# Hand-synchronised three-stage decoder layer (windowed attention, retention-style cross attention, dense plus expert feed-forward) in raw Bass over five engine streams

A Trainium2 kernel in raw Bass, reviewed for correctness before it was run.

## The reference

~~~python
import numpy as np
import jax
import jax.numpy as jnp
def _softmax(x, axis=-1):
    return jax.nn.softmax(x, axis=axis)
def _gelu(x):
    return jax.nn.gelu(x, approximate=True)
def _silu(x):
    return jax.nn.silu(x)
def _sigmoid(x):
    return jax.nn.sigmoid(x)
def _layernorm(x, axis=-1, eps=1e-05):
    m = jnp.mean(x, axis=axis, keepdims=True)
    v = jnp.var(x, axis=axis, keepdims=True)
    return (x - m) / jnp.sqrt(v + eps)
def _scatter_add(tgt, idx, src, axis=0):
    return tgt.at[idx].add(src)
def _segment_sum(src, seg, n):
    return jax.ops.segment_sum(src, seg, n)
kernel_name = 'mk_decoder_preln_d1_seqx_r8_b1c0e4'
def setup_inputs(seed: int=0):
    np.random.seed(seed)
    _w = jnp.asarray
    def _rec_inputs():
        import jax
        import jax.numpy as jnp
        _rk = jax.random.key(seed)
        x = 7.22e-05 + 1 * jax.random.normal(jax.random.fold_in(_rk, 1), (16, 128, 256), jnp.float32)
        _lenS = 128 - jax.random.randint(jax.random.fold_in(_rk, 7), (16,), 0, max(1, 128 // 4) + 1, jnp.int32)
        _lenS2 = 128 - jax.random.randint(jax.random.fold_in(_rk, 8), (16,), 0, max(1, 128 // 4) + 1, jnp.int32)
        _ctx_2048P = jax.random.normal(jax.random.fold_in(_rk, 11), (16, 16, 256), jnp.float32)
        _ctx_2048c = jax.random.dirichlet(jax.random.fold_in(_rk, 511), 0.3 * jnp.ones((16,), jnp.float32), (16, 128))
        _ctx_2048t = jnp.einsum('bsk,bkd->bsd', _ctx_2048c, _ctx_2048P)
        _ctx_2048t = _ctx_2048t * jax.lax.rsqrt(jnp.mean(jnp.square(_ctx_2048t)) + 1e-12) * 0.953939
        ctx_2048 = 4.13588e-05 + 0.999923 * (_ctx_2048t + 0.3 * jax.random.normal(jax.random.fold_in(_rk, 611), (16, 128, 256), jnp.float32))
        return (x, ctx_2048)
    x, ctx_2048 = _rec_inputs()
    def _L0_attn_setup():
        import jax, jax.numpy as jnp
        import numpy as np
        D_MODEL = 256
        N_HEADS = 16
        D_HEAD = D_MODEL // N_HEADS
        WINDOW = 64
        SCALE = D_HEAD ** (-0.5)
        key = jax.random.key(seed)
        ks = jax.random.split(key, 5)
        B, S = (2, 512)
        x = jax.random.normal(ks[0], (B, S, D_MODEL), dtype=jnp.float32)
        W_qkv = jax.random.normal(ks[1], (D_MODEL, 3 * D_MODEL), dtype=jnp.float32) * D_MODEL ** (-0.5)
        b_qkv = jax.random.normal(ks[2], (3 * D_MODEL,), dtype=jnp.float32) * 0.02
        W_out = jax.random.normal(ks[3], (D_MODEL, D_MODEL), dtype=jnp.float32) * D_MODEL ** (-0.5)
        b_out = jax.random.normal(ks[4], (D_MODEL,), dtype=jnp.float32) * 0.02
        return {'x': x, 'W_qkv': W_qkv, 'b_qkv': b_qkv, 'W_out': W_out, 'b_out': b_out}
    _L0_attn_all = _L0_attn_setup()
    _L0_attn_in = {k: v for k, v in _L0_attn_all.items() if k in ('W_qkv', 'b_qkv', 'W_out', 'b_out')}
    del _L0_attn_all
    def _L0_xattn_setup():
        import jax, jax.numpy as jnp
        import numpy as np
        B, S, DIM, HD = (4, 128, 256, 128)
        H = DIM // HD
        GN_EPS = 0.001
        def _decay_masks(n_heads, seq_len):
            gam = 1.0 - 2.0 ** (-5.0 - jnp.arange(n_heads, dtype=jnp.float32))
            idx = jnp.arange(seq_len, dtype=jnp.float32)
            expo = idx[None, :] - idx[:, None]
            D = jnp.where(expo[None, :, :] <= 0, gam[:, None, None] ** expo[None, :, :], 0.0)
            return D / jnp.sqrt(D.sum(axis=-1))[:, None, :]
        key = jax.random.key(seed)
        ks = jax.random.split(key, 8)
        x = jax.random.normal(ks[0], (B, S, DIM), dtype=jnp.float32)
        k = jax.random.normal(ks[1], (B, S, DIM), dtype=jnp.float32)
        v = jax.random.normal(ks[2], (B, S, DIM), dtype=jnp.float32)
        Wh = jax.random.normal(ks[3], (H, HD, HD), dtype=jnp.float32) / np.sqrt(HD)
        wg_w = jax.random.normal(ks[4], (DIM, DIM), dtype=jnp.float32) / np.sqrt(DIM)
        wo_w = jax.random.normal(ks[5], (DIM, DIM), dtype=jnp.float32) / np.sqrt(DIM)
        gn_gamma = jnp.ones((DIM,), dtype=jnp.float32)
        gn_beta = jnp.zeros((DIM,), dtype=jnp.float32)
        return {'x': x, 'k': k, 'v': v, 'Wh': Wh, 'wg_w': wg_w, 'wo_w': wo_w, 'gn_gamma': gn_gamma, 'gn_beta': gn_beta}
    _L0_xattn_all = _L0_xattn_setup()
    _L0_xattn_in = {k: v for k, v in _L0_xattn_all.items() if k in ('Wh', 'wg_w', 'wo_w', 'gn_gamma', 'gn_beta')}
    del _L0_xattn_all
    def _L0_ffn_setup():
        import jax, jax.numpy as jnp
        import numpy as np
        DIM = 256
        N_EXPERTS = 8
        TOP_K = 2
        key = jax.random.key(seed)
        ks = jax.random.split(key, 5)
        x = jax.random.normal(ks[0], (4, 512, DIM), dtype=jnp.float32)
        W_up = jax.random.normal(ks[1], (DIM, DIM), dtype=jnp.float32) * (1.0 / np.sqrt(DIM))
        W_down = jax.random.normal(ks[2], (DIM, DIM), dtype=jnp.float32) * (1.0 / np.sqrt(DIM))
        W_gate = jax.random.normal(ks[3], (N_EXPERTS, DIM), dtype=jnp.float32) * (1.0 / np.sqrt(DIM))
        W_expert = jax.random.normal(ks[4], (DIM, DIM), dtype=jnp.float32) * (1.0 / np.sqrt(DIM))
        return {'x': x, 'W_up': W_up, 'W_down': W_down, 'W_gate': W_gate, 'W_expert': W_expert}
    _L0_ffn_all = _L0_ffn_setup()
    _L0_ffn_in = {k: v for k, v in _L0_ffn_all.items() if k in ('W_up', 'W_down', 'W_gate', 'W_expert')}
    del _L0_ffn_all
    return {'x': x, 'ctx_2048': ctx_2048, 'L0_attn_W_qkv': _L0_attn_in['W_qkv'], 'L0_attn_b_qkv': _L0_attn_in['b_qkv'], 'L0_attn_W_out': _L0_attn_in['W_out'], 'L0_attn_b_out': _L0_attn_in['b_out'], 'L0_xattn_Wh': _L0_xattn_in['Wh'], 'L0_xattn_wg_w': _L0_xattn_in['wg_w'], 'L0_xattn_wo_w': _L0_xattn_in['wo_w'], 'L0_xattn_gn_gamma': _L0_xattn_in['gn_gamma'], 'L0_xattn_gn_beta': _L0_xattn_in['gn_beta'], 'L0_ffn_W_up': _L0_ffn_in['W_up'], 'L0_ffn_W_down': _L0_ffn_in['W_down'], 'L0_ffn_W_gate': _L0_ffn_in['W_gate'], 'L0_ffn_W_expert': _L0_ffn_in['W_expert']}
def reference(x, ctx_2048, L0_attn_W_qkv, L0_attn_b_qkv, L0_attn_W_out, L0_attn_b_out, L0_xattn_Wh, L0_xattn_wg_w, L0_xattn_wo_w, L0_xattn_gn_gamma, L0_xattn_gn_beta, L0_ffn_W_up, L0_ffn_W_down, L0_ffn_W_gate, L0_ffn_W_expert):
    import jax
    import jax.numpy as jnp
    def _L0_attn_ref(x, W_qkv, b_qkv, W_out, b_out):
        import jax, jax.numpy as jnp
        import numpy as np
        D_MODEL = 256
        N_HEADS = 16
        D_HEAD = D_MODEL // N_HEADS
        WINDOW = 64
        SCALE = D_HEAD ** (-0.5)
        B, S, D = x.shape
        nb = S // WINDOW
        qkv = x @ W_qkv + b_qkv
        q, k, v = jnp.split(qkv, 3, axis=-1)
        def to_blocks(t):
            return t.reshape(B, nb, WINDOW, N_HEADS, D_HEAD).transpose(0, 3, 1, 2, 4)
        q, k, v = (to_blocks(q), to_blocks(k), to_blocks(v))
        scores = jnp.einsum('bhnqd,bhnkd->bhnqk', q, k) * SCALE
        causal = jnp.tril(jnp.ones((WINDOW, WINDOW), dtype=bool))
        scores = jnp.where(causal, scores, -jnp.inf)
        attn = jax.nn.softmax(scores, axis=-1)
        out = jnp.einsum('bhnqk,bhnkd->bhnqd', attn, v)
        out = out.transpose(0, 2, 3, 1, 4).reshape(B, S, D)
        return out @ W_out + b_out
    def _L0_xattn_ref(x, k, v, Wh, wg_w, wo_w, gn_gamma, gn_beta):
        import jax, jax.numpy as jnp
        import numpy as np
        B, S, DIM, HD = (4, 128, 256, 128)
        H = DIM // HD
        GN_EPS = 0.001
        def _decay_masks(n_heads, seq_len):
            gam = 1.0 - 2.0 ** (-5.0 - jnp.arange(n_heads, dtype=jnp.float32))
            idx = jnp.arange(seq_len, dtype=jnp.float32)
            expo = idx[None, :] - idx[:, None]
            D = jnp.where(expo[None, :, :] <= 0, gam[:, None, None] ** expo[None, :, :], 0.0)
            return D / jnp.sqrt(D.sum(axis=-1))[:, None, :]
        b, s, dim = x.shape
        h, hd, _ = Wh.shape
        xh = x.reshape(b, s, h, hd)
        kh = k.reshape(b, s, h, hd)
        vh = v.reshape(b, s, h, hd)
        Q = jnp.einsum('bshd,hde->bshe', xh, Wh)
        K = jnp.einsum('bshd,hde->bshe', kh, Wh)
        V = jnp.einsum('bshd,hde->bshe', vh, Wh)
        scores = jnp.einsum('bshe,bthe->bhst', Q, K) / jnp.sqrt(jnp.float32(hd))
        Dn = _decay_masks(h, s)
        masked = scores * Dn[None, :, :, :]
        A = jnp.maximum(jnp.abs(masked.sum(axis=0)), 1.0)
        O = jnp.einsum('hst,bthe->bshe', A, V).reshape(b, s, dim)
        mu = O.mean(axis=-1, keepdims=True)
        var = O.var(axis=-1, keepdims=True)
        Y = (O - mu) / jnp.sqrt(var + GN_EPS) * gn_gamma + gn_beta
        W = jax.nn.relu(x @ wg_w)
        return W * Y @ wo_w
    def _L0_ffn_ref(x, W_up, W_down, W_gate, W_expert):
        import jax, jax.numpy as jnp
        import numpy as np
        DIM = 256
        N_EXPERTS = 8
        TOP_K = 2
        logits = jnp.einsum('bsd,ed->bse', x, W_gate)
        routing_weights, selected_experts = jax.lax.top_k(logits, TOP_K)
        shared_out = jnp.einsum('bsd,od->bso', jax.nn.relu(jnp.einsum('bsd,od->bso', x, W_up)), W_down)
        rw = jax.nn.softmax(routing_weights, axis=-1)
        expert_out = jnp.einsum('bsd,do->bso', x, W_expert)
        moe_out = jnp.sum(rw, axis=-1, keepdims=True) * expert_out
        return shared_out + moe_out
    x = x + _L0_attn_ref(_layernorm(x, axis=-1), L0_attn_W_qkv, L0_attn_b_qkv, L0_attn_W_out, L0_attn_b_out)
    x = x + _L0_xattn_ref(_layernorm(x, axis=-1), ctx_2048, ctx_2048, L0_xattn_Wh, L0_xattn_wg_w, L0_xattn_wo_w, L0_xattn_gn_gamma, L0_xattn_gn_beta)
    x = x + _L0_ffn_ref(_layernorm(x, axis=-1), L0_ffn_W_up, L0_ffn_W_down, L0_ffn_W_gate, L0_ffn_W_expert)
    return x
_drawn_inputs = setup_inputs
def setup_inputs(seed=0):
    import zlib
    import numpy as np
    out = dict(_drawn_inputs(seed))
    spreads = {'L0_xattn_gn_gamma': (1.0, 0.2), 'L0_xattn_gn_beta': (0.0, 0.1)}
    factors = {'L0_attn_b_out': 3.044, 'L0_ffn_W_gate': 8.0}
    for name, (base, spread) in spreads.items():
        noise = np.random.default_rng([zlib.crc32(name.encode()), seed]).standard_normal(out[name].shape)
        drawn = base * np.exp(spread * noise) if base else spread * noise
        out[name] = jnp.asarray(drawn.astype(out[name].dtype))
    for name, factor in factors.items():
        out[name] = (out[name] * factor).astype(out[name].dtype)
    return out
~~~

## The kernel

A first version; none has passed the check yet.

The kernel runs the whole pre-norm decoder layer with x resident in SBUF, in eight chunks of two sequences. A first loop software-pipelines windowed attention of chunk i with the cross-attention projections of chunk i-1, summing the cross scores over the whole batch in `c_bank`. A second loop computes the retention output, gated projection and feed-forward, overlapping adjacent chunks. Every cross-engine dependency is a counted semaphore, and all eight PSUM banks are named and reused by hand.

~~~python
from contextlib import ExitStack
import concourse.bass as bass
from concourse import mybir
ALU = mybir.AluOpType
ACT = mybir.ActivationFunctionType
F32 = mybir.dt.float32
BF16 = mybir.dt.bfloat16
AX_X = mybir.AxisListType.X
P = 128
LN_EPS = 1e-5
GN_EPS = 1e-3
WINDOW = 64
HEADS = 16
DH = 16
ATT_SCALE = float(DH) ** -0.5
def kernel_body(nc, x, ctx_in, w_qkv, b_qk, b_v, w_out, b_out, wh, wg, wo, gamma, beta,
                              w_up, w_down, w_gate, w_expert, ident_in, mask_sel_in, mask_in, decay_in, out):
    B, S, D = x.shape
    KT = D // P
    TPC = 2
    NC = B // TPC
    TOK = TPC * P
    NW = S // WINDOW
    HPH = HEADS // KT
    PAIRS = HEADS // 2
    VW = DH + 1
    E = w_gate.shape[0]
    assert S == P and D == 2 * P and NW == 2
    with ExitStack() as ctx:
        def sb(name, shape, dt=F32):
            return ctx.enter_context(nc.sbuf_tensor(name, shape, dt))
        def pb(name):
            return ctx.enter_context(nc.psum_tensor(name, [P, 512], F32))
        def sem(name):
            return ctx.enter_context(nc.semaphore(name))
        x_all = sb("x_all", [P, NC, TPC * D])
        v_all = sb("v_all", [P, KT, NC, TOK])
        wT_all = sb("wT_all", [P, KT, NC, TOK])
        wqkv_sb = sb("wqkv_sb", [P, KT, 3 * D])
        wout_sb = sb("wout_sb", [P, KT, D])
        wh_sb = sb("wh_sb", [P, KT, P])
        whT_sb = sb("whT_sb", [P, KT, P])
        gram_sb = sb("gram_sb", [P, KT, P])
        wg_sb = sb("wg_sb", [P, KT, D])
        wo_sb = sb("wo_sb", [P, KT, D])
        wup_sb = sb("wup_sb", [P, KT, D])
        wdn_sb = sb("wdn_sb", [P, KT, D])
        wgate_sb = sb("wgate_sb", [E, D])
        wupT_sb = sb("wupT_sb", [P, KT, D])
        wdnT_sb = sb("wdnT_sb", [P, KT, D])
        wex_sb = sb("wex_sb", [P, KT, D + E])
        bqk_sb = sb("bqk_sb", [P, 2 * KT])
        bv_sb = sb("bv_sb", [P, D])
        bout_sb = sb("bout_sb", [P, D])
        gb_sb = sb("gb_sb", [P, 2 * KT])
        ident = sb("ident", [P, P])
        mask_sel = sb("mask_sel", [P, P], BF16)
        mask = sb("mask", [P, WINDOW], BF16)
        decay = sb("decay", [P, KT, P])
        zeros = sb("zeros", [P, 2 * P], BF16)
        minus_half, ln_eps, gn_eps = (sb(n, [P, TPC]) for n in ("minus_half", "ln_eps", "gn_eps"))
        hn = sb("hn", [P, TPC, D])
        ctx_sb = sb("ctx_sb", [P, TPC, D])
        hT = sb("hT", [P, KT, TOK])
        kT = sb("kT", [P, KT, TOK])
        qT = sb("qT", [P, KT, TOK])
        k_heads = sb("k_heads", [P, KT, HPH, TOK])
        v_pairs = sb("v_pairs", [P, TPC, NW, PAIRS, 2, VW])
        probs = [sb(f"probs{n}", [P, HPH, WINDOW]) for n in range(2)]
        probsT = [sb(f"probsT{n}", [P, 512]) for n in range(2)]
        rowmax = sb("rowmax", [P, 2, HPH])
        rsum = sb("rsum", [P, TPC, HEADS])
        att = sb("att", [P, TPC, D])
        attT = sb("attT", [P, KT, TOK])
        x1n = sb("x1n", [P, TPC, D])
        x1nT = sb("x1nT", [P, KT, TOK])
        qpT = sb("qpT", [P, KT, TOK])
        ctxT = sb("ctxT", [P, KT, TOK])
        bn1, bn2, bn3, bn4 = (sb(f"bn{n}", [P, TPC, 6]) for n in range(1, 5))
        mv1, mv2, mv3, mv4 = (sb(f"mv{n}", [P, TPC, 2]) for n in range(1, 5))
        ve1, ve2, ve3, ve4 = (sb(f"ve{n}", [P, TPC]) for n in range(1, 5))
        rs1, rs2, rs3, rs4 = (sb(f"rs{n}", [P, TPC]) for n in range(1, 5))
        dec = sb("dec", [P, KT * P])
        dabs = sb("dabs", [P, KT * P])
        aT = sb("aT", [P, KT, P])
        on = sb("on", [P, TPC, D])
        yT = sb("yT", [P, KT, TOK])
        zT = sb("zT", [P, KT, TOK])
        x2n = sb("x2n", [P, TPC, D])
        x2nT = sb("x2nT", [P, KT, TOK])
        uT = sb("uT", [P, KT, TOK])
        top = sb("top", [P, TPC, 8])
        ldiff = sb("ldiff", [P, TPC])
        esec = sb("esec", [P, TPC])
        eden = sb("eden", [P, TPC])
        einv = sb("einv", [P, TPC])
        rw = sb("rw", [P, TPC])
        s_bank = [pb("s_bank0"), pb("s_bank1")]
        t_bank = [pb("t_bank0"), pb("t_bank1")]
        o_bank = pb("o_bank")
        g_bank = [pb("g_bank0"), pb("g_bank1")]
        c_bank = pb("c_bank")
        ld_x0, ld_x, ld_ctx, ld_wqkv, ld_const, ld_w = map(
            sem, "ld_x0 ld_x ld_ctx ld_wqkv ld_const ld_w".split())
        pool_const = sem("pool_const")
        turned, turned_out = sem("turned"), sem("turned_out")
        hT_ps, k_ps, q_ps, v_ps, attT_ps, y_ps = map(sem, "hT_ps k_ps q_ps v_ps attT_ps y_ps".split())
        x1nT_ps, w_ps, qp_ps, ctxT_ps, vx_ps, sc_ps = map(sem, "x1nT_ps w_ps qp_ps ctxT_ps vx_ps sc_ps".split())
        s_ps, pT_ps, pv_ps = map(sem, "s_ps pT_ps pv_ps".split())
        hT_sb, k_sb, q_sb, v_sb, attT_sb, x1_sb = map(sem, "hT_sb k_sb q_sb v_sb attT_sb x1_sb".split())
        x1nT_sb, w_sb, qp_sb, ctxT_sb, vx_sb = map(sem, "x1nT_sb w_sb qp_sb ctxT_sb vx_sb".split())
        max_sb, sub_sb, exp_sb, pT_sb, rsum_sb, att_sb = map(sem, "max_sb sub_sb exp_sb pT_sb rsum_sb att_sb".split())
        kh_dma = sem("kh_dma")
        st1, ag1, pe1, ps1, hn_sb, xb_sb = map(sem, "st1 ag1 pe1 ps1 hn_sb xb_sb".split())
        st2, ag2, pe2, ps2, x1n_sb = map(sem, "st2 ag2 pe2 ps2 x1n_sb".split())
        st3, ag3, pe3, ps3, on_sb = map(sem, "st3 ag3 pe3 ps3 on_sb".split())
        st4, ag4, pe4, ps4, x2n_sb = map(sem, "st4 ag4 pe4 ps4 x2n_sb".split())
        dec_sb, abs_sb, aT_sb = map(sem, "dec_sb abs_sb aT_sb".split())
        o_ps, yT_ps, z_ps, x2nT_ps, up_ps, ex_ps, dn_ps = map(sem, "o_ps yT_ps z_ps x2nT_ps up_ps ex_ps dn_ps".split())
        yT_sb, zT_sb, x2_sb, x2nT_sb, uT_sb = map(sem, "yT_sb zT_sb x2_sb x2nT_sb uT_sb".split())
        top_sb, ld_sb, es_sb, ed_sb, ei_sb, rw_sb, acc_sb, out_sb = map(
            sem, "top_sb ld_sb es_sb ed_sb ei_sb rw_sb acc_sb out_sb".split())
        st_out = sem("st_out")
        x_dram = x.rearrange("(c t) s d -> s c t d", t=TPC)
        ctx_dram = ctx_in.rearrange("(c t) s d -> s c t d", t=TPC)
        out_dram = out.rearrange("(c t) s d -> s c t d", t=TPC)
        def tiles(ap):
            return ap.rearrange("p (t d) -> p t d", t=TPC)
        def halves(bank, n=512):
            return bank[:, 0:n].rearrange("p (k n) -> p k n", k=KT)
        def split(w):
            return w.rearrange("(k p) n -> p k n", p=P)
        UNITS = TPC * KT
        NK = KT * HPH
        LOADS_CONST = 6
        LOADS_W = 11
        block = ctx.enter_context(nc.Block())
        @block.sync
        def _(sp):
            sp.dma_start(tiles(x_all[:, 0, :]), x_dram[:, 0]).then_inc(ld_x0, 16)
            sp.dma_start(x_all[:, 1:NC, :].rearrange("p c (t d) -> p c t d", t=TPC), x_dram[:, 1:NC]).then_inc(ld_x, 16)
            sp.dma_start(ctx_sb[:, :, :], ctx_dram[:, 0]).then_inc(ld_ctx, 16)
            def spread_keys(c):
                sp.wait_ge(k_sb, c + 1)
                for k in range(KT):
                    for h in range(HPH):
                        rows = slice(DH * h, DH * h + DH)
                        sp.dma_start(k_heads[rows, k, h, :], kT[rows, k, :]).then_inc(kh_dma, 16)
            sp.wait_ge(pool_const, 1)
            spread_keys(0)
            with sp.Fori(1, NC) as c:
                spread_keys(c)
                sp.wait_ge(ctxT_ps, c)
                sp.dma_start(ctx_sb[:, :, :], ctx_dram[:, c]).then_inc(ld_ctx, 16)
            with sp.Fori(0, NC) as c:
                sp.wait_ge(out_sb, TPC * (c + 1))
                sp.dma_start(out_dram[:, c], tiles(x_all[:, c, :])).then_inc(st_out, 16)
            sp.wait_ge(st_out, 16 * NC)
        @block.gpsimd
        def _(pool):
            pool.memset(minus_half[:, :], -0.5)
            pool.memset(ln_eps[:, :], LN_EPS)
            pool.memset(gn_eps[:, :], GN_EPS)
            pool.memset(zeros[:, :], 0.0)
            pool.memset(k_heads[:, :, :, :], 0.0).then_inc(pool_const, 1)
            pool.memset(v_pairs[:, :, :, :, :, :], 0.0).then_inc(pool_const, 1)
            pool.wait_ge(pool_const, 2)
            for h in range(2):
                rows = slice(WINDOW * h, WINDOW * h + WINDOW)
                pool.memset(v_pairs[rows, :, :, :, h, DH:VW], 1.0).then_inc(pool_const, 1)
                pool.wait_ge(pool_const, 3 + h)
            def rsqrt(c, mv, ve, rs, ag, pe, ps, eps):
                pool.wait_ge(ag, TPC * (c + 1))
                pool.tensor_tensor(ve[:, :], mv[:, :, 1], eps[:, :], ALU.add).then_inc(pe, 1)
                pool.wait_ge(pe, c + 1)
                pool.tensor_tensor(rs[:, :], ve[:, :], minus_half[:, :], ALU.pow).then_inc(ps, 1)
            def add_bias(c):
                pool.wait_ge(hn_sb, TPC * (c + 1))
                for t in range(TPC):
                    xt = x_all[:, c, t * D:(t + 1) * D]
                    pool.tensor_tensor(xt, xt, bout_sb[:, :], ALU.add).then_inc(xb_sb, 1)
            rsqrt(0, mv1, ve1, rs1, ag1, pe1, ps1, ln_eps)
            pool.wait_ge(ld_w, LOADS_W * 16)
            add_bias(0)
            with pool.Fori(0, NC - 1) as i:
                rsqrt(i + 1, mv1, ve1, rs1, ag1, pe1, ps1, ln_eps)
                add_bias(i + 1)
                rsqrt(i, mv2, ve2, rs2, ag2, pe2, ps2, ln_eps)
            rsqrt(NC - 1, mv2, ve2, rs2, ag2, pe2, ps2, ln_eps)
            rsqrt(0, mv3, ve3, rs3, ag3, pe3, ps3, gn_eps)
            with pool.Fori(1, NC) as c:
                rsqrt(c, mv3, ve3, rs3, ag3, pe3, ps3, gn_eps)
                rsqrt(c - 1, mv4, ve4, rs4, ag4, pe4, ps4, ln_eps)
            rsqrt(NC - 1, mv4, ve4, rs4, ag4, pe4, ps4, ln_eps)
        @block.scalar
        def _(act):
            act.dma_start(ident[:, :], ident_in).then_inc(ld_const, 16)
            act.dma_start(wqkv_sb[:, :, :], split(w_qkv)).then_inc(ld_wqkv, 16)
            act.dma_start(bqk_sb[:, :], b_qk).then_inc(ld_const, 16)
            act.dma_start(bv_sb[:, :], b_v).then_inc(ld_const, 16)
            act.dma_start(mask_sel[:, :], mask_sel_in).then_inc(ld_const, 16)
            act.dma_start(mask[:, :], mask_in).then_inc(ld_const, 16)
            act.dma_start(decay[:, :, :], decay_in).then_inc(ld_const, 16)
            act.dma_start(gb_sb[:, 0:KT], gamma).then_inc(ld_w, 16)
            act.dma_start(wh_sb[:, :, :], wh.rearrange("h d e -> d h e")).then_inc(ld_w, 16)
            act.dma_start(wup_sb[:, :, :], split(w_up)).then_inc(ld_w, 16)
            act.dma_start(wdn_sb[:, :, :], split(w_down)).then_inc(ld_w, 16)
            act.dma_start(wgate_sb[:, :], w_gate).then_inc(ld_w, 16)
            act.dma_start(wout_sb[:, :, :], split(w_out)).then_inc(ld_w, 16)
            act.dma_start(bout_sb[:, :], b_out).then_inc(ld_w, 16)
            act.dma_start(wg_sb[:, :, :], split(wg)).then_inc(ld_w, 16)
            act.dma_start(wo_sb[:, :, :], split(wo)).then_inc(ld_w, 16)
            act.dma_start(wex_sb[:, :, 0:D], split(w_expert)).then_inc(ld_w, 16)
            act.dma_start(gb_sb[:, KT:2 * KT], beta).then_inc(ld_w, 16)
            def hT_out(c):
                act.wait_ge(hT_ps, c + 1)
                act.activation(hT[:, :, :], halves(g_bank[0]), ACT.Copy).then_inc(hT_sb, 1)
            def k_out(c, bank):
                act.wait_ge(k_ps, c + 1)
                for k in range(KT):
                    last = act.activation(kT[:, k, :], halves(bank)[:, k, :], ACT.Identity,
                                          bias=bqk_sb[:, KT + k:KT + k + 1])
                last.then_inc(k_sb, 1)
            def q_out(c, bank):
                act.wait_ge(q_ps, c + 1)
                for k in range(KT):
                    last = act.activation(qT[:, k, :], halves(bank)[:, k, :], ACT.Identity,
                                          bias=bqk_sb[:, k:k + 1])
                last.then_inc(q_sb, 1)
            def exps(i, u):
                act.wait_ge(sub_sb, UNITS * i + u + 1)
                p = probs[u % 2]
                act.activation(p[:, :, :], p[:, :, :], ACT.Exp, scale=ATT_SCALE).then_inc(exp_sb, 1)
            def probsT_out(i, u):
                act.wait_ge(pT_ps, UNITS * i + u + 1)
                act.activation(probsT[u % 2][:, :], t_bank[u % 2][:, :], ACT.Copy).then_inc(pT_sb, 1)
            def attention(i, first, last):
                exps(i, 0)
                if not first:
                    act.wait_ge(x1nT_ps, i)
                    act.activation(x1nT[:, :, :], halves(g_bank[1]), ACT.Copy).then_inc(x1nT_sb, 1)
                exps(i, 1)
                probsT_out(i, 0)
                exps(i, 2)
                probsT_out(i, 1)
                exps(i, 3)
                if not first:
                    act.wait_ge(w_ps, i)
                    act.activation(wT_all[:, :, i - 1, :], halves(g_bank[0]), ACT.Relu).then_inc(w_sb, 1)
                probsT_out(i, 2)
                if not first:
                    act.wait_ge(qp_ps, i)
                    act.activation(qpT[:, :, :], halves(g_bank[1]), ACT.Copy).then_inc(qp_sb, 1)
                probsT_out(i, 3)
                if not last:
                    hT_out(i + 1)
                act.wait_ge(ctxT_ps, i + 1)
                act.activation(ctxT[:, :, :], halves(g_bank[1]), ACT.Copy).then_inc(ctxT_sb, 1)
                if not last:
                    k_out(i + 1, g_bank[0])
                    q_out(i + 1, g_bank[1])
                act.wait_ge(attT_ps, i + 1)
                act.activation(attT[:, :, :], halves(g_bank[1]), ACT.Copy).then_inc(attT_sb, 1)
                act.wait_ge(vx_ps, i + 1)
                act.activation(v_all[:, :, i, :], halves(g_bank[1]), ACT.Copy).then_inc(vx_sb, 1)
            act.wait_ge(ld_const, 16 * LOADS_CONST)
            hT_out(0)
            k_out(0, g_bank[1])
            q_out(0, g_bank[0])
            for n, (dst, src) in enumerate((
                    (whT_sb[:, :, :], halves(g_bank[0], KT * P)),
                    (wupT_sb[:, :, :], halves(g_bank[1])),
                    (wdnT_sb[:, :, :], halves(g_bank[0])),
                    (wex_sb[:, :, D:D + E], halves(g_bank[1], KT * E)),
                    (gram_sb[:, :, :], halves(g_bank[0], KT * P)))):
                act.wait_ge(turned, n + 1)
                act.activation(dst, src, ACT.Copy).then_inc(turned_out, 1)
            attention(0, True, False)
            with act.Fori(1, NC - 1) as i:
                attention(i, False, False)
            attention(NC - 1, False, True)
            act.wait_ge(x1nT_ps, NC)
            act.activation(x1nT[:, :, :], halves(g_bank[1]), ACT.Copy).then_inc(x1nT_sb, 1)
            act.wait_ge(w_ps, NC)
            act.activation(wT_all[:, :, NC - 1, :], halves(g_bank[0]), ACT.Relu).then_inc(w_sb, 1)
            act.wait_ge(qp_ps, NC)
            act.activation(qpT[:, :, :], halves(g_bank[1]), ACT.Copy).then_inc(qp_sb, 1)
            act.wait_ge(ld_w, 16 * LOADS_W)
            def y_out(c):
                act.wait_ge(yT_ps, c + 1)
                for k in range(KT):
                    act.activation(yT[:, k, :], halves(t_bank[0])[:, k, :], ACT.Identity,
                                   scale=gb_sb[:, k:k + 1], bias=gb_sb[:, KT + k:KT + k + 1]).then_inc(yT_sb, 1)
            def second(c, head, tail):
                if head:
                    act.wait_ge(x2nT_ps, c)
                    act.activation(x2nT[:, :, :], halves(t_bank[1]), ACT.Copy).then_inc(x2nT_sb, 1)
                if tail:
                    y_out(c)
                if head:
                    act.wait_ge(up_ps, c)
                    act.activation(uT[:, :, :], halves(s_bank[0]), ACT.Relu).then_inc(uT_sb, 1)
                    act.wait_ge(ld_sb, c)
                    act.activation(esec[:, :], ldiff[:, :], ACT.Exp).then_inc(es_sb, 1)
            second(0, False, True)
            with act.Fori(1, NC) as c:
                second(c, True, True)
            second(NC, True, False)
        @block.vector
        def _(dve):
            def norm_stats(c, src, bn, mv, st, ag, source=None):
                dve.wait_ge(ld_x0, 16)
                if source is not None:
                    dve.wait_ge(source, c + 1)
                for t in range(TPC):
                    dve.bn_stats(bn[:, t, :], src(t)).then_inc(st, 1)
                dve.drain()
                for t in range(TPC):
                    dve.bn_aggr(mv[:, t, :], bn[:, t, :]).then_inc(ag, 1)
            def normalize(c, src, dst, mv, rs, ps, done):
                dve.wait_ge(ps, c + 1)
                for t in range(TPC):
                    dve.tensor_scalar(dst[:, t, :], src(t), mv[:, t, 0:1], rs[:, t:t + 1],
                                      ALU.subtract, ALU.mult).then_inc(done, 1)
            def x_tile(c):
                return lambda t: x_all[:, c, t * D:(t + 1) * D]
            def o_tile(t):
                return o_bank[:, t * D:(t + 1) * D]
            def soften(i, u, started):
                bank = s_bank[u % 2][:, :].rearrange("p (h k) -> p h k", h=HPH)
                dve.wait_ge(s_ps, UNITS * i + u + 1)
                dve.tensor_reduce(rowmax[:, u % 2, :], bank, AX_X, ALU.max).then_inc(max_sb, 1)
                dve.wait_ge(max_sb, UNITS * i + u + 1)
                if started or u >= 2:
                    dve.wait_ge(pT_ps, UNITS * i + u - 1)
                dve.tensor_tensor(probs[u % 2][:, :, :], bank,
                                  rowmax[:, u % 2, :].unsqueeze(2).broadcast_to([P, HPH, WINDOW]),
                                  ALU.subtract).then_inc(sub_sb, 1)
            def v_out(c, bank):
                dve.wait_ge(v_ps, c + 1)
                src = bank[:, :].rearrange("p (t j h d) -> p t j h d", t=TPC, h=2, d=DH)
                bias = bv_sb[:, :].rearrange("p (j h d) -> p j h d", h=2, d=DH)
                for w in range(NW):
                    for h in range(2):
                        wr = slice(WINDOW * w, WINDOW * w + WINDOW)
                        hr = slice(WINDOW * h, WINDOW * h + WINDOW)
                        last = dve.tensor_tensor(
                            v_pairs[hr, :, w, :, h, 0:DH], src[wr, :, :, h, :],
                            bias[wr, :, h, :].unsqueeze(1).broadcast_to([WINDOW, TPC, PAIRS, DH]), ALU.add)
                last.then_inc(v_sb, 1)
            def att_out(i, t):
                o = o_bank[:, 0:HEADS * VW].rearrange("p (h v) -> p h v", v=VW)
                dve.wait_ge(pv_ps, UNITS * i + KT * (t + 1))
                dve.reciprocal(rsum[:, t, :], o[:, :, DH]).then_inc(rsum_sb, 1)
                dve.wait_ge(rsum_sb, TPC * i + t + 1)
                dve.tensor_tensor(att[:, t, :].rearrange("p (h d) -> p h d", d=DH), o[:, :, 0:DH],
                                  rsum[:, t, :].unsqueeze(2).broadcast_to([P, HEADS, DH]),
                                  ALU.mult).then_inc(att_sb, 1)
            def x1_out(i):
                dve.wait_ge(y_ps, i + 1)
                dve.wait_ge(xb_sb, TPC * (i + 1))
                dve.tensor_tensor(x_all[:, i, :], g_bank[0][:, :], x_all[:, i, :], ALU.add).then_inc(x1_sb, 1)
                norm_stats(i, x_tile(i), bn2, mv2, st2, ag2, x1_sb)
                normalize(i, x_tile(i), x1n, mv2, rs2, ps2, x1n_sb)
            def attention(i, started, last):
                soften(i, 0, started)
                soften(i, 1, started)
                if not last:
                    norm_stats(i + 1, x_tile(i + 1), bn1, mv1, st1, ag1)
                soften(i, 2, started)
                soften(i, 3, started)
                if not last:
                    normalize(i + 1, x_tile(i + 1), hn, mv1, rs1, ps1, hn_sb)
                att_out(i, 0)
                att_out(i, 1)
                if not last:
                    v_out(i + 1, g_bank[0])
                x1_out(i)
            dve.wait_ge(ld_x0, 16)
            norm_stats(0, x_tile(0), bn1, mv1, st1, ag1)
            normalize(0, x_tile(0), hn, mv1, rs1, ps1, hn_sb)
            dve.wait_ge(ld_const, 16 * LOADS_CONST)
            dve.wait_ge(pool_const, 4)
            v_out(0, g_bank[1])
            dve.wait_ge(ld_x, 16)
            attention(0, False, False)
            with dve.Fori(1, NC - 1) as i:
                attention(i, True, False)
            attention(NC - 1, True, True)
            dve.wait_ge(sc_ps, NC)
            dve.tensor_tensor(dec[:, :], c_bank[:, 0:KT * P], decay[:, :, :].rearrange("p k n -> p (k n)"),
                              ALU.mult).then_inc(dec_sb, 1)
            dve.wait_ge(dec_sb, 1)
            dve.scalar_tensor_tensor(out=dabs[:, :], in0=dec[:, :], scalar=-1.0, in1=dec[:, :],
                                     op0=ALU.mult, op1=ALU.max).then_inc(abs_sb, 1)
            dve.wait_ge(abs_sb, 1)
            dve.tensor_scalar(aT[:, :, :].rearrange("p k n -> p (k n)"), dabs[:, :], 1.0, None,
                              ALU.max).then_inc(aT_sb, 1)
            def o_norm(c):
                norm_stats(c, o_tile, bn3, mv3, st3, ag3, o_ps)
                normalize(c, o_tile, on, mv3, rs3, ps3, on_sb)
            def gate(c):
                dve.wait_ge(yT_sb, KT * (c + 1))
                dve.tensor_tensor(zT[:, :, :], yT[:, :, :], wT_all[:, :, c, :], ALU.mult).then_inc(zT_sb, 1)
            def x2_out(c):
                dve.wait_ge(z_ps, c + 1)
                dve.tensor_tensor(x_all[:, c, :], g_bank[1][:, :], x_all[:, c, :], ALU.add).then_inc(x2_sb, 1)
                norm_stats(c, x_tile(c), bn4, mv4, st4, ag4, x2_sb)
                normalize(c, x_tile(c), x2n, mv4, rs4, ps4, x2n_sb)
            def finish(c):
                dve.wait_ge(ld_x0, 16)
                dve.wait_ge(ex_ps, c + 1)
                for t, bank in enumerate((s_bank[1], g_bank[0])):
                    dve.max(top[:, t, :], bank[:, D:D + E]).then_inc(top_sb, 1)
                dve.wait_ge(top_sb, TPC * (c + 1))
                dve.tensor_tensor(ldiff[:, :], top[:, :, 1], top[:, :, 0], ALU.subtract).then_inc(ld_sb, 1)
                dve.wait_ge(es_sb, c + 1)
                dve.tensor_scalar(eden[:, :], esec[:, :], 1.0, None, ALU.add).then_inc(ed_sb, 1)
                dve.wait_ge(ed_sb, c + 1)
                dve.reciprocal(einv[:, :], eden[:, :]).then_inc(ei_sb, 1)
                dve.wait_ge(ei_sb, c + 1)
                for t in range(TPC):
                    last = dve.scalar_tensor_tensor(out=rw[:, t:t + 1], in0=esec[:, t:t + 1], scalar=einv[:, t:t + 1],
                                                    in1=einv[:, t:t + 1], op0=ALU.mult, op1=ALU.add)
                last.then_inc(rw_sb, 1)
                dve.wait_ge(dn_ps, c + 1)
                dve.tensor_tensor(x_all[:, c, :], c_bank[:, :], x_all[:, c, :], ALU.add).then_inc(acc_sb, 1)
                dve.wait_ge(rw_sb, c + 1)
                dve.wait_ge(acc_sb, c + 1)
                for t, bank in enumerate((s_bank[1], g_bank[0])):
                    xt = x_all[:, c, t * D:(t + 1) * D]
                    dve.scalar_tensor_tensor(out=xt, in0=bank[:, 0:D], scalar=rw[:, t:t + 1], in1=xt,
                                             op0=ALU.mult, op1=ALU.add).then_inc(out_sb, 1)
            o_norm(0)
            gate(0)
            o_norm(1)
            x2_out(0)
            with dve.Fori(1, NC - 1) as c:
                gate(c)
                o_norm(c + 1)
                x2_out(c)
                finish(c - 1)
            gate(NC - 1)
            x2_out(NC - 1)
            finish(NC - 2)
            finish(NC - 1)
        @block.tensor
        def _(pe):
            def turn(bank, src, done):
                for k in range(KT):
                    for t in range(TPC):
                        last = pe.transpose(bank[:, k * TOK + t * P:k * TOK + t * P + P], src(t, k), ident[:, :])
                last.then_inc(done, 1)
            def by_block(tile):
                return lambda t, k: tile[:, t, k * P:(k + 1) * P]
            def features(bank, w, col, srcT, done):
                for f in range(KT):
                    for k in range(KT):
                        last = pe.matmul(bank[:, f * TOK:(f + 1) * TOK], w[:, k, col + f * P:col + (f + 1) * P],
                                         srcT[:, k, :], start=(k == 0), stop=(k == KT - 1))
                last.then_inc(done, 1)
            def tokens(bank, srcT, w, col, done):
                for t in range(TPC):
                    for k in range(KT):
                        last = pe.matmul(bank[:, t * D:(t + 1) * D], srcT[:, k, t * P:(t + 1) * P],
                                         w[:, k, col:col + D], start=(k == 0), stop=(k == KT - 1))
                last.then_inc(done, 1)
            def scores(i, u, started):
                t, k = divmod(u, KT)
                bank = s_bank[u % 2]
                if started or u >= 2:
                    pe.wait_ge(sub_sb, UNITS * i + u - 1)
                if u == 0:
                    pe.wait_ge(kh_dma, 16 * NK * (i + 1))
                    pe.wait_ge(q_sb, i + 1)
                pe.matmul(bank[:, :], mask_sel[:, :], mask[:, :].unsqueeze(1).broadcast_to([P, HPH, WINDOW]),
                          start=True, stop=False, skip_group_check=True)
                for w in range(NW):
                    at = t * P + w * WINDOW
                    last = pe.matmul(bank[WINDOW * w:WINDOW * (w + 1), :], qT[:, k, at:at + WINDOW],
                                     k_heads[:, k, :, at:at + WINDOW], start=False, stop=True,
                                     skip_group_check=True)
                last.then_inc(s_ps, 1)
            def turn_probs(i, u, started):
                pe.wait_ge(exp_sb, UNITS * i + u + 1)
                if started or u >= 2:
                    pe.wait_ge(pT_sb, UNITS * i + u - 1)
                for j in range(HPH // 2):
                    src = probs[u % 2][:, 2 * j:2 * j + 2, :].rearrange("p h k -> p (h k)")
                    last = pe.transpose(t_bank[u % 2][:, j * P:(j + 1) * P], src, ident[:, :])
                last.then_inc(pT_ps, 1)
            def values(i, u, started):
                t, k = divmod(u, KT)
                pe.wait_ge(pT_sb, UNITS * i + u + 1)
                if u == 0:
                    pe.wait_ge(v_sb, i + 1)
                if k == 0 and (started or t):
                    pe.wait_ge(att_sb, TPC * i + t)
                for j in range(HPH // 2):
                    pair = k * HPH // 2 + j
                    for w in range(NW):
                        last = pe.matmul(
                            o_bank[WINDOW * w:WINDOW * (w + 1), pair * 2 * VW:(pair + 1) * 2 * VW],
                            probsT[u % 2][:, j * P + WINDOW * w:j * P + WINDOW * (w + 1)],
                            v_pairs[:, t, w, pair, :, :].rearrange("p h v -> p (h v)"), start=True, stop=True)
                last.then_inc(pv_ps, 1)
            def cross_turn(c):
                pe.wait_ge(x1n_sb, TPC * (c + 1))
                pe.wait_ge(vx_sb, c + 1)
                turn(g_bank[1], by_block(x1n), x1nT_ps)
            def cross_gate(c):
                pe.wait_ge(x1nT_sb, c + 1)
                pe.wait_ge(x1_sb, c + 1)
                features(g_bank[0], wg_sb, 0, x1nT, w_ps)
            def cross_queries(c):
                for h in range(KT):
                    last = pe.matmul(g_bank[1][:, h * TOK:(h + 1) * TOK], gram_sb[:, h, :], x1nT[:, h, :],
                                     start=True, stop=True)
                last.then_inc(qp_ps, 1)
            def cross_scores(c):
                pe.wait_ge(qp_sb, c + 1)
                for t in range(TPC):
                    for h in range(KT):
                        last = pe.matmul(c_bank[:, h * P:(h + 1) * P], ctxT[:, h, t * P:(t + 1) * P],
                                         qpT[:, h, t * P:(t + 1) * P], start=False, stop=True,
                                         skip_group_check=True)
                last.then_inc(sc_ps, 1)
            def attention(i, first, last):
                started = not first
                scores(i, 0, started)
                scores(i, 1, started)
                if not first:
                    cross_turn(i - 1)
                scores(i, 2, started)
                turn_probs(i, 0, started)
                scores(i, 3, started)
                turn_probs(i, 1, started)
                values(i, 0, started)
                if not first:
                    cross_gate(i - 1)
                turn_probs(i, 2, started)
                values(i, 1, started)
                if not first:
                    cross_queries(i - 1)
                turn_probs(i, 3, started)
                values(i, 2, started)
                values(i, 3, started)
                if not first:
                    cross_scores(i - 1)
                if not last:
                    pe.wait_ge(hn_sb, TPC * (i + 2))
                    if first:
                        pe.wait_ge(turned_out, 5)
                    else:
                        pe.wait_ge(w_sb, i)
                    turn(g_bank[0], by_block(hn), hT_ps)
                if first:
                    pe.wait_ge(turned_out, 4)
                else:
                    pe.wait_ge(qp_sb, i)
                pe.wait_ge(ld_ctx, 16 * (i + 1))
                turn(g_bank[1], by_block(ctx_sb), ctxT_ps)
                if not last:
                    pe.wait_ge(hT_sb, i + 2)
                    features(g_bank[0], wqkv_sb, D, hT, k_ps)
                    pe.wait_ge(ctxT_sb, i + 1)
                    features(g_bank[1], wqkv_sb, 0, hT, q_ps)
                    pe.wait_ge(k_sb, i + 2)
                    tokens(g_bank[0], hT, wqkv_sb, 2 * D, v_ps)
                    pe.wait_ge(q_sb, i + 2)
                else:
                    pe.wait_ge(ctxT_sb, i + 1)
                pe.wait_ge(att_sb, TPC * (i + 1))
                turn(g_bank[1], by_block(att), attT_ps)
                pe.wait_ge(attT_sb, i + 1)
                if not last:
                    pe.wait_ge(v_sb, i + 2)
                else:
                    pe.wait_ge(w_sb, i)
                tokens(g_bank[0], attT, wout_sb, 0, y_ps)
                for h in range(KT):
                    for t in range(TPC):
                        mm = pe.matmul(g_bank[1][:, h * TOK + t * P:h * TOK + (t + 1) * P],
                                       ctxT[:, h, t * P:(t + 1) * P], wh_sb[:, h, :], start=True, stop=True)
                mm.then_inc(vx_ps, 1)
            pe.wait_ge(ld_const, 16 * LOADS_CONST)
            pe.wait_ge(hn_sb, TPC)
            turn(g_bank[0], by_block(hn), hT_ps)
            pe.wait_ge(ld_wqkv, 16)
            pe.wait_ge(hT_sb, 1)
            features(g_bank[1], wqkv_sb, D, hT, k_ps)
            features(g_bank[0], wqkv_sb, 0, hT, q_ps)
            pe.wait_ge(k_sb, 1)
            tokens(g_bank[1], hT, wqkv_sb, 2 * D, v_ps)
            pe.wait_ge(ld_w, 16 * LOADS_W)
            pe.wait_ge(q_sb, 1)
            for h in range(KT):
                mm = pe.transpose(g_bank[0][:, h * P:(h + 1) * P], wh_sb[:, h, :], ident[:, :])
            mm.then_inc(turned, 1)
            pe.wait_ge(v_sb, 1)
            turn(g_bank[1], by_block(wup_sb), turned)
            pe.wait_ge(turned_out, 1)
            turn(g_bank[0], by_block(wdn_sb), turned)
            pe.wait_ge(turned_out, 2)
            for k in range(KT):
                mm = pe.transpose(g_bank[1][:, k * E:(k + 1) * E], wgate_sb[:, k * P:(k + 1) * P], ident[0:E, 0:E])
            mm.then_inc(turned, 1)
            pe.wait_ge(turned_out, 3)
            for h in range(KT):
                mm = pe.matmul(g_bank[0][:, h * P:(h + 1) * P], whT_sb[:, h, :], whT_sb[:, h, :], start=True, stop=True)
            mm.then_inc(turned, 1)
            pe.wait_ge(pool_const, 4)
            pe.matmul(c_bank[:, 0:KT * P], zeros[:, 0:P], zeros[:, 0:KT * P], start=True, stop=True,
                      skip_group_check=True)
            attention(0, True, False)
            with pe.Fori(1, NC - 1) as i:
                attention(i, False, False)
            attention(NC - 1, False, True)
            cross_turn(NC - 1)
            cross_gate(NC - 1)
            cross_queries(NC - 1)
            cross_scores(NC - 1)
            def cross_out(c):
                if type(c) is not int or c > 0:
                    pe.wait_ge(on_sb, TPC * c)
                for h in range(KT):
                    mm = pe.matmul(o_bank[:, :].rearrange("p (t h e) -> p t h e", t=TPC, h=KT)[:, :, h, :],
                                   aT[:, h, :], v_all[:, h, c, :], start=True, stop=True)
                mm.then_inc(o_ps, 1)
            def second(c, head, tail, more):
                if head:
                    pe.wait_ge(x2n_sb, TPC * c)
                    turn(t_bank[1], by_block(x2n), x2nT_ps)
                if tail:
                    pe.wait_ge(on_sb, TPC * (c + 1))
                    turn(t_bank[0], by_block(on), yT_ps)
                if more:
                    cross_out(c + 1)
                if head:
                    pe.wait_ge(x2nT_sb, c)
                    features(s_bank[0], wupT_sb, 0, x2nT, up_ps)
                if tail:
                    pe.wait_ge(zT_sb, c + 1)
                    tokens(g_bank[1], zT, wo_sb, 0, z_ps)
                if head:
                    if type(c) is not int or c > 1:
                        pe.wait_ge(out_sb, TPC * (c - 1))
                    for t, bank in enumerate((s_bank[1], g_bank[0])):
                        for k in range(KT):
                            mm = pe.matmul(bank[:, 0:D + E], x2nT[:, k, t * P:(t + 1) * P], wex_sb[:, k, :],
                                           start=(k == 0), stop=(k == KT - 1))
                    mm.then_inc(ex_ps, 1)
                    pe.wait_ge(uT_sb, c)
                    tokens(c_bank, uT, wdnT_sb, 0, dn_ps)
            pe.wait_ge(aT_sb, 1)
            cross_out(0)
            second(0, False, True, True)
            second(1, True, True, True)
            with pe.Fori(2, NC - 1) as c:
                second(c, True, True, True)
            second(NC - 1, True, True, False)
            second(NC, True, False, False)
def kernel(**inputs):
    import ml_dtypes
    import numpy as np
    import concourse.bacc as _bacc
    from concourse import mybir as _mybir
    from concourse.bass_utils import run_bass_kernel_spmd as _run
    a = {n: np.ascontiguousarray(v) for n, v in inputs.items()}
    b_qkv = a["L0_attn_b_qkv"]
    d = b_qkv.size // 3
    s = a["x"].shape[1]
    window = 64
    mask_sel = np.zeros((P, P), ml_dtypes.bfloat16)
    mask_sel[np.arange(P) % window, np.arange(P)] = 1
    mask = np.zeros((P, window), ml_dtypes.bfloat16)
    mask[:window][np.triu_indices(window, 1)] = -1e30
    heads = a["L0_xattn_Wh"].shape[0]
    hd = a["L0_xattn_Wh"].shape[1]
    gam = (1.0 - 2.0 ** (-5.0 - np.arange(heads))).astype(np.float32)
    idx = np.arange(s, dtype=np.float32)
    expo = idx[None, :] - idx[:, None]
    dm = np.where(expo[None] <= 0, gam[:, None, None] ** expo[None], np.float32(0)).astype(np.float32)
    dm = dm / np.sqrt(dm.sum(axis=-1))[:, None, :]
    decay = np.ascontiguousarray((dm / np.sqrt(np.float32(hd))).transpose(2, 0, 1), np.float32)
    arrays = {
        "x": a["x"], "ctx": a["ctx_2048"], "w_qkv": a["L0_attn_W_qkv"],
        "b_qk": b_qkv[:2 * d].reshape(2 * d // P, P).T,
        "b_v": np.broadcast_to(b_qkv[2 * d:], (P, d)),
        "w_out": a["L0_attn_W_out"], "b_out": np.broadcast_to(a["L0_attn_b_out"], (P, d)),
        "wh": a["L0_xattn_Wh"], "wg": a["L0_xattn_wg_w"], "wo": a["L0_xattn_wo_w"],
        "gamma": a["L0_xattn_gn_gamma"].reshape(d // P, P).T, "beta": a["L0_xattn_gn_beta"].reshape(d // P, P).T,
        "w_up": a["L0_ffn_W_up"], "w_down": a["L0_ffn_W_down"], "w_gate": a["L0_ffn_W_gate"],
        "w_expert": a["L0_ffn_W_expert"],
        "ident": np.eye(P, dtype=np.float32), "mask_sel": mask_sel, "mask": mask, "decay": decay,
    }
    arrays = {f"in_{n}_dram": np.ascontiguousarray(v) for n, v in arrays.items()}
    nc = _bacc.Bacc("TRN2", target_bir_lowering=False, num_devices=1)
    args = [nc.dram_tensor(n, v.shape, _mybir.dt.from_np(v.dtype), kind="ExternalInput").ap()
            for n, v in arrays.items()]
    args.append(nc.dram_tensor("out_0_dram", a["x"].shape, _mybir.dt.from_np(a["x"].dtype),
                               kind="ExternalOutput").ap())
    kernel_body(nc, *args)
    r = _run(nc, [arrays], core_ids=[0])
    return r.results[0]["out_0_dram"]
~~~

## The check

The check is the build for the chip, then a run in the instruction-level simulator with its race detector on. The run must end, and the outputs must be finite and agree with the reference within bounds. The ways it can end:

A. it passes
B. a data race: two accesses to the same memory (SBUF, PSUM or DRAM) that nothing orders, a PSUM bank conflict among them
C. a semaphore race: a wait that different increments can meet, or an increment or clear that is not ordered with a wait and can change what the wait sees
D. deadlock or hang: instructions wait on each other for ever, whether the build finds the cycle, the simulator stops, or the run times out
E. NaN or inf turns up in an output or on the way
F. wrong values: finite, but they differ from the reference by more than the check allows
G. a read of memory that was never written or still holds another tile's data, or an access out of bounds
H. the build refuses the kernel: no space, an operand or instruction that the hardware rules do not allow, or a check of the builder such as low-precision accumulation
I. the chip stops the program with an error

## The review, before the run

**Least trusted place: `norm_stats`.** `bn_stats` increments `st`, but nothing waits on `st`. The read-after-write into `bn_aggr` on the same engine rests on `dve.drain()` alone. Every other VectorE read-after-write here uses a semaphore (`max_sb`, `rsum_sb`, `dec_sb`, `acc_sb`). The Trainium skill ("PSUM — Partial Sum Buffer") says a drain waits until the engine is fully idle, so `bn` has landed. The remaining risk is that the race detector does not credit a drain. Reuse of `bn` and `rs` is closed by `ag` → Pool → `ps`, and by DVE order; for `mv`, `normalize`'s read is closed by `dve.drain()` before the next `bn_aggr`.

**PSUM, first loop.**
- `g_bank[0]` passes through w, hT, k, v, y. Each write follows its reader's semaphore: `w_sb` i (or `turned_out` 5), `hT_sb` i+2, `k_sb` i+2, `v_sb` i+2, then `x1_sb` in `cross_gate`.
- `g_bank[1]` passes through x1nT, qp, ctxT, q, attT, vx. It is gated by `vx_sb`, `x1nT_sb`, `qp_sb`, `ctxT_sb`, `q_sb` and `attT_sb`.
- In the prologue, `turned`/`turned_out` 1–5 alternate banks in the same order on PE and ACT.
- `s_bank`: `sub_sb >= 4i+u-1` is exactly the unit two earlier. `t_bank` has the same form on `pT_sb`.
- `o_bank`: `att_sb >= 2i+t` precedes each new tile.
- `c_bank`: one zero matmul with `start=True` sets the bits on columns 0:256, then all score matmuls use `start=False`. No other group opens there until `aT_sb`.
- The mask matmul covers the full 128×512 bank before the two 64-row accumulations.

**PSUM, second loop.** The `ex` banks wait `out_sb >= 2(c-1)`, which is `finish(c-2)`. That wait also protects `c_bank`. `t_bank[0]` is safe because `on_sb` for c+1 follows `gate(c)`, which waited on `yT_sb`. `g_bank[1]` is safe because `zT_sb` follows `x2_out` of the earlier chunk.

**SBUF reuse.**
- `k_heads` and `kT`: `kh_dma` must reach 256(i+1). The next 16 DMAs need `k_sb` i+2, which PE enables only after all scores of chunk i. No partial count can satisfy that wait.
- `probs` is rewritten only after `pT_ps`. `probsT` is safe because `turn_probs` of u+2 follows `values` of u in PE order.
- `v_pairs` is rewritten after `v_ps`, which follows all `values`. Its ones columns and zeros are covered by `pool_const` 4.
- `ctx_sb` is reloaded after `ctxT_ps >= c`.
- `x_all`: `add_bias` waits on `hn_sb`, `x1_out` waits on `xb_sb`, and stores wait on `out_sb`.

**Counts and progress.** `LOADS_CONST` is 6 and `LOADS_W` is 11; both match the DMAs issued. First-loop trips are 0, 1–6, 7 on PE, ACT and DVE. Pool's mv1/mv2 order matches DVE. In the second loop Pool's mv3(c), mv4(c-1) order matches `o_norm(c+1)`, `x2_out(c)`. PE `second` runs 0..8, giving eight each of `o_ps`, `z_ps`, `ex_ps` and `dn_ps`. No wait cycle was found.

**Layouts and operands.** Head pairs, `w_up`/`w_down` transposes, Wh·Whᵀ, the transposed decay and the (h e) output order match the reference. Each VectorE tensor op has at most one PSUM tensor input, as the Trainium skill ("PSUM — Partial Sum Buffer") requires. `v_out` moves 64 partitions between offsets 0 and 64, but its two inputs share a start. `tensor_tensor` patterns have at most three free dimensions. The five-dimensional `v_pairs` memset needs its contiguous dimensions merged, a small build risk. SBUF use is roughly 150 KiB per partition, and the eight banks fit.

**Numerics.** The diagonal is always unmasked, so each row maximum is finite and each row sum at least 1. Masked entries become exp of about -2.5e29, which is zero. `rw` equals (e+1)/(1+e), matching the summed softmax. Matmuls are fp32 apart from the bf16 mask and zero operands.

The extra `dve.wait_ge(ld_x0, 16)` lines are redundant and harmless.

A 0.70, B 0.11, C 0.02, D 0.03, E 0.01, F 0.04, G 0.02, H 0.06, I 0.01

Forecast: A

## The result

The version passed the check.

## Why

The build, the run, the race detector and the value comparison all accepted this version. No earlier version and no run with a line removed is shown. The reasons below come from tracing the code, and every "would have" is not run.

**Cross-score accumulation in `c_bank`.** Both heads share one bank across all eight chunks. The zero matmul on `c_bank[:, 0:KT * P]` is the only one there with `start=True` before `aT_sb`, and every score matmul has `start=False`. Suppose instead that each head's first score matmul carried `start=True`. Head 1's start would clear the whole bank's bits in its quadrants. Head 0's matmul for the second sequence would then overwrite the first sequence's sum: finite, wrong values.

**`ctxT` held across an iteration.** Chunk i-1's context must survive into `attention(i)`. `cross_scores(i - 1)` comes before `turn(g_bank[1], by_block(ctx_sb), ctxT_ps)` in PE order, and ACT overwrites `ctxT` only after `act.wait_ge(ctxT_ps, i + 1)`. With the two calls swapped, nothing would hold chunk i-1's context for its scores.

**Sixteen DMAs on one semaphore.** PE waits `16 * NK * (i + 1)`, which is 256 per chunk. The next batch needs `k_sb` at i+2, and PE enables that only after the scores of chunk i. So 256(i+1) cannot be reached with part of a batch missing. A wait on a smaller total could pass before every head's rows had landed.

**`bn_stats` into `bn_aggr`.** Nothing waits on `st1` to `st4`; `dve.drain()` alone orders the pair. The detector accepted it. Without the drain, the semaphores in `norm_stats` would leave this read after write unordered.

**First use of banks in the second loop.** `second(1, …)` skips the `out_sb` wait before writing `s_bank[1]` and `g_bank[0]`.
- For `g_bank[0]`, the last reader is ACT's Relu into `wT_all`. ACT issues it before the `qpT` copy, whose `qp_sb` PE awaits in `cross_scores(NC - 1)`.
- For `s_bank[1]`, PE's wait on `exp_sb` in `turn_probs` implies that the subtraction has finished.
- For `o_bank`, `pe.wait_ge(att_sb, TPC * (i + 1))` in the last `attention` covers `cross_out(0)`.

**Steady state of the second loop.** The `ex` banks and `c_bank` wait `out_sb >= 2(c-1)`, which means `finish(c-2)` is done. `zT` is rewritten by `gate(c+1)` only after `x2_out(c)` waited for `z_ps`. `on` is rewritten only after `o_ps` of the next `cross_out`, which PE issues after turning the old `on`.

**Progress.** Pool runs mv1(i+1), bias(i+1), mv2(i), then mv3(c), mv4(c-1). DVE produces `ag` in the same orders. Exchanging two of these calls could leave Pool waiting for statistics that DVE reaches only after Pool's other result.

**Numerics.** The diagonal is never masked, so each row maximum is an unmasked score. Masked entries give an exponential of zero.

**What the pass does not settle.** The weight is `rw = e/(1+e) + 1/(1+e)`, which is 1 for any finite `e`. Agreement of the output therefore barely tests the router logits, `top` or `ldiff`. The pass also does not show which waits are needed; several, such as the repeated `dve.wait_ge(ld_x0, 16)`, are redundant.

## On a chip

The pass leaves open whether `dve.drain()` orders `bn_stats` before `bn_aggr` on silicon. The Trainium skill ("PSUM — Partial Sum Buffer") supports this by saying that a drain waits for the engine to go fully idle. The pass does not show the accuracy of Pool's `ALU.pow` or ScalarE's `Exp` in this kernel on a chip.

## The review in hindsight

The forecast was right. The deciding step was pairing each rewrite of a bank with the semaphore of its last reader, with counts, as in "`s_bank`: `sub_sb >= 4i+u-1` is exactly the unit two earlier". It did the same for `kh_dma` with 256(i+1). It also singled out the one VectorE read after write that no semaphore wait orders, and named the real question: whether the detector credits a drain. The pass shows that the detector accepts the pair here; with no run that lacks the drain, it does not show that the drain is the reason.

There is one real gap. For the second loop it wrote "The `ex` banks wait `out_sb >= 2(c-1)`", but at c=1 the code skips that wait. The hand-over of `s_bank[1]` and `g_bank[0]` from the first loop was left open. `o_bank` likewise has no wait of its own in `cross_out(0)`. These close through `exp_sb`, `qp_sb` after ACT's Relu, and the last `att_sb` wait.

It also counted `rw` as matching the softmax sum without noting that the value is 1 for any finite logits, so the check is nearly blind to the routing path.

## What to carry to other kernels

In a hand-synchronised pipeline, name the last reader of each buffer and the wait that covers it, and do so separately for the first trip, the steady state and the hand-over between loops. When several accumulation groups are open at once in the same PSUM bank and quadrants, check that the first matmul there carries a start and that no later one does until all of them have finished, because a start clears the whole bank's bits in the quadrants it writes. When several DMAs share one semaphore, check that the awaited total cannot be reached with any of them missing.
